# Start-up scale bounds: reordering the PSUM bank 7 matmuls and moving the DVE reads of SPREAD into an earlier step

A Trainium2 kernel in raw Bass, reviewed for correctness before it was run.

## The reference

~~~python
import numpy as np
import jax
import jax.numpy as jnp
def _softmax(x, axis=-1):
    return jax.nn.softmax(x, axis=axis)
def _gelu(x):
    return jax.nn.gelu(x, approximate=True)
def _silu(x):
    return jax.nn.silu(x)
def _sigmoid(x):
    return jax.nn.sigmoid(x)
def _layernorm(x, axis=-1, eps=1e-05):
    m = jnp.mean(x, axis=axis, keepdims=True)
    v = jnp.var(x, axis=axis, keepdims=True)
    return (x - m) / jnp.sqrt(v + eps)
def _scatter_add(tgt, idx, src, axis=0):
    return tgt.at[idx].add(src)
def _segment_sum(src, seg, n):
    return jax.ops.segment_sum(src, seg, n)
kernel_name = 'mk_vit_tower_d1_tok_img512_r4_1c4fde'
def setup_inputs(seed: int=0):
    np.random.seed(seed)
    _w = jnp.asarray
    def _rec_inputs():
        import jax
        import jax.numpy as jnp
        _rk = jax.random.key(seed)
        x = 7.22013e-05 + 1.00017 * jax.random.normal(jax.random.fold_in(_rk, 1), (8, 512, 64, 2), jnp.float32)
        return x
    x = _rec_inputs()
    def _L0_tok_setup():
        import jax, jax.numpy as jnp
        import numpy as np
        B, L, C = (8, 512, 64)
        D = C // 8
        def _attn(q, k, v, scale):
            scores = jnp.einsum('bld,bmd->blm', q, k) / scale
            w = jax.nn.softmax(scores, axis=-1)
            return jnp.einsum('blm,bmd->bld', w, v)
        key = jax.random.key(seed)
        ks = jax.random.split(key, 16)
        he = lambda k, cin, cout: jax.random.normal(k, (cin, cout), jnp.float32) * np.sqrt(2.0 / cin)
        inp = {'x': jax.random.normal(ks[0], (B, L, C, 2), jnp.float32)}
        dims = [D, D, C, D, D, C, D, D, C, D, D, C]
        for i, dout in enumerate(dims):
            inp[f'w{i + 1}'] = he(ks[i + 1], C, dout)
        inp['alpha'] = jnp.zeros((1,), jnp.float32)
        inp['gamma'] = jnp.zeros((1,), jnp.float32)
        return inp
    _L0_tok_all = _L0_tok_setup()
    _L0_tok_in = {k: v for k, v in _L0_tok_all.items() if k in ('w1', 'w2', 'w3', 'w4', 'w5', 'w6', 'w7', 'w8', 'w9', 'w10', 'w11', 'w12', 'alpha', 'gamma')}
    del _L0_tok_all
    def _L0_attn_setup():
        import jax, jax.numpy as jnp
        import numpy as np
        LEAK = 0.95
        SPECTRAL_RADIUS = 1.2
        SPARSITY = 0.1
        EPS_LN = 1e-05
        def _ln(x, g, b):
            m = jnp.mean(x, axis=-1, keepdims=True)
            v = jnp.var(x, axis=-1, keepdims=True)
            return (x - m) / jnp.sqrt(v + EPS_LN) * g + b
        key = jax.random.key(seed)
        ks = jax.random.split(key, 12)
        Bsz, S, D, H = (8, 512, 128, 256)
        x = jax.random.normal(ks[0], (Bsz, S, D), jnp.float32)
        W_in = jax.random.uniform(ks[1], (H, D), jnp.float32, -1.0, 1.0) / jnp.sqrt(D)
        W_res = jax.random.normal(ks[2], (H, H), jnp.float32)
        mask = (jax.random.uniform(ks[3], (H, H)) > SPARSITY).astype(jnp.float32)
        W_res = W_res * mask
        est_radius = jnp.sqrt(H * (1.0 - SPARSITY))
        W_res = W_res * (SPECTRAL_RADIUS / est_radius)
        A = -jnp.ones((H,), jnp.float32) * 10.0
        W_B = jax.random.normal(ks[4], (H, D), jnp.float32) / jnp.sqrt(D)
        w_delta = jax.random.normal(ks[5], (D,), jnp.float32) / jnp.sqrt(D)
        b_delta = jnp.zeros((), jnp.float32)
        ro_g = jnp.ones((H,), jnp.float32)
        ro_b = jnp.zeros((H,), jnp.float32)
        W_ro = jax.random.normal(ks[6], (D, H), jnp.float32) / jnp.sqrt(H)
        b_ro = jnp.zeros((D,), jnp.float32)
        W_gate = jax.random.normal(ks[7], (D, D), jnp.float32) / jnp.sqrt(D)
        b_gate = jnp.zeros((D,), jnp.float32)
        norm_g = jnp.ones((D,), jnp.float32)
        norm_b = jnp.zeros((D,), jnp.float32)
        return {'x': x, 'norm_g': norm_g, 'norm_b': norm_b, 'W_in': W_in, 'W_res': W_res, 'A': A, 'W_B': W_B, 'w_delta': w_delta, 'b_delta': b_delta, 'ro_g': ro_g, 'ro_b': ro_b, 'W_ro': W_ro, 'b_ro': b_ro, 'W_gate': W_gate, 'b_gate': b_gate}
    _L0_attn_all = _L0_attn_setup()
    _L0_attn_in = {k: v for k, v in _L0_attn_all.items() if k in ('norm_g', 'norm_b', 'W_in', 'W_res', 'A', 'W_B', 'w_delta', 'b_delta', 'ro_g', 'ro_b', 'W_ro', 'b_ro', 'W_gate', 'b_gate')}
    del _L0_attn_all
    def _L0_ffn_setup():
        import jax, jax.numpy as jnp
        import numpy as np
        MARK_AX, OP_ADD, OP_SUB = (0, 1, 2)
        ALU_LO, ALU_HI = (16, 32)
        AX_CARRY_LO, AX_CARRY_HI = (48, 64)
        OPCODE_BASE = 80
        OUTPUT_LO, OUTPUT_HI, CARRY = (128, 144, 160)
        NIB_A, NIB_B, OP_START = (0, 1, 10)
        RESULT, CARRY_OUT = (100, 101)
        GE_POS, GE_DIM = (8, 160)
        OPC_ADD, OPC_SUB = (25, 26)
        B, S, D = (8, 1024, 128)
        def _decode_nibble(x, base):
            return jnp.argmax(x[..., base:base + 16] > 0.5, axis=-1).astype(x.dtype)
        def _pipeline(h, W, b):
            for i in range(3):
                h = jnp.einsum('bspd,od->bspo', h, W[i]) + b[i]
                if i < 2:
                    h = jax.nn.relu(h)
            return h
        key = jax.random.key(seed)
        kx, k1, k2, k3, k4 = jax.random.split(key, 5)
        x_bd = jax.random.uniform(kx, (B, S, D), dtype=jnp.float32)
        Wa = jax.random.normal(k1, (3, GE_DIM, GE_DIM), dtype=jnp.float32) * 0.05
        ba = jax.random.normal(k2, (3, GE_DIM), dtype=jnp.float32) * 0.05
        Ws = jax.random.normal(k3, (3, GE_DIM, GE_DIM), dtype=jnp.float32) * 0.05
        bs = jax.random.normal(k4, (3, GE_DIM), dtype=jnp.float32) * 0.05
        return {'x_bd': x_bd, 'Wa': Wa, 'ba': ba, 'Ws': Ws, 'bs': bs}
    _L0_ffn_all = _L0_ffn_setup()
    _L0_ffn_in = {k: v for k, v in _L0_ffn_all.items() if k in ('Wa', 'ba', 'Ws', 'bs')}
    del _L0_ffn_all
    return {'x': x, 'L0_tok_w1': _L0_tok_in['w1'], 'L0_tok_w2': _L0_tok_in['w2'], 'L0_tok_w3': _L0_tok_in['w3'], 'L0_tok_w4': _L0_tok_in['w4'], 'L0_tok_w5': _L0_tok_in['w5'], 'L0_tok_w6': _L0_tok_in['w6'], 'L0_tok_w7': _L0_tok_in['w7'], 'L0_tok_w8': _L0_tok_in['w8'], 'L0_tok_w9': _L0_tok_in['w9'], 'L0_tok_w10': _L0_tok_in['w10'], 'L0_tok_w11': _L0_tok_in['w11'], 'L0_tok_w12': _L0_tok_in['w12'], 'L0_tok_alpha': _L0_tok_in['alpha'], 'L0_tok_gamma': _L0_tok_in['gamma'], 'L0_attn_norm_g': _L0_attn_in['norm_g'], 'L0_attn_norm_b': _L0_attn_in['norm_b'], 'L0_attn_W_in': _L0_attn_in['W_in'], 'L0_attn_W_res': _L0_attn_in['W_res'], 'L0_attn_A': _L0_attn_in['A'], 'L0_attn_W_B': _L0_attn_in['W_B'], 'L0_attn_w_delta': _L0_attn_in['w_delta'], 'L0_attn_b_delta': _L0_attn_in['b_delta'], 'L0_attn_ro_g': _L0_attn_in['ro_g'], 'L0_attn_ro_b': _L0_attn_in['ro_b'], 'L0_attn_W_ro': _L0_attn_in['W_ro'], 'L0_attn_b_ro': _L0_attn_in['b_ro'], 'L0_attn_W_gate': _L0_attn_in['W_gate'], 'L0_attn_b_gate': _L0_attn_in['b_gate'], 'L0_ffn_Wa': _L0_ffn_in['Wa'], 'L0_ffn_ba': _L0_ffn_in['ba'], 'L0_ffn_Ws': _L0_ffn_in['Ws'], 'L0_ffn_bs': _L0_ffn_in['bs']}
def reference(x, L0_tok_w1, L0_tok_w2, L0_tok_w3, L0_tok_w4, L0_tok_w5, L0_tok_w6, L0_tok_w7, L0_tok_w8, L0_tok_w9, L0_tok_w10, L0_tok_w11, L0_tok_w12, L0_tok_alpha, L0_tok_gamma, L0_attn_norm_g, L0_attn_norm_b, L0_attn_W_in, L0_attn_W_res, L0_attn_A, L0_attn_W_B, L0_attn_w_delta, L0_attn_b_delta, L0_attn_ro_g, L0_attn_ro_b, L0_attn_W_ro, L0_attn_b_ro, L0_attn_W_gate, L0_attn_b_gate, L0_ffn_Wa, L0_ffn_ba, L0_ffn_Ws, L0_ffn_bs):
    import jax
    import jax.numpy as jnp
    def _L0_tok_ref(x, w1, w2, w3, w4, w5, w6, w7, w8, w9, w10, w11, w12, alpha, gamma):
        import jax, jax.numpy as jnp
        import numpy as np
        B, L, C = (8, 512, 64)
        D = C // 8
        def _attn(q, k, v, scale):
            scores = jnp.einsum('bld,bmd->blm', q, k) / scale
            w = jax.nn.softmax(scores, axis=-1)
            return jnp.einsum('blm,bmd->bld', w, v)
        ecg = x[:, :, :, 0]
        pcg = x[:, :, :, 1]
        proj = lambda f, w: jnp.einsum('blc,cd->bld', f, w)
        scale = jnp.sqrt(jnp.asarray(D, x.dtype))
        qkv_ecg_intra = _attn(proj(ecg, w1), proj(ecg, w2), proj(ecg, w3), scale)
        qkv_ecg_inter = _attn(proj(ecg, w4), proj(pcg, w5), proj(pcg, w6), scale)
        ecg_out = qkv_ecg_inter + alpha * qkv_ecg_intra
        qkv_pcg_intra = _attn(proj(pcg, w7), proj(pcg, w8), proj(pcg, w9), scale)
        qkv_pcg_inter = _attn(proj(pcg, w10), proj(ecg, w11), proj(ecg, w12), scale)
        pcg_out = qkv_pcg_inter + gamma * qkv_pcg_intra
        return jnp.concatenate([ecg_out, pcg_out], axis=-1)
    def _L0_attn_ref(x, norm_g, norm_b, W_in, W_res, A, W_B, w_delta, b_delta, ro_g, ro_b, W_ro, b_ro, W_gate, b_gate):
        import jax, jax.numpy as jnp
        import numpy as np
        LEAK = 0.95
        SPECTRAL_RADIUS = 1.2
        SPARSITY = 0.1
        EPS_LN = 1e-05
        def _ln(x, g, b):
            m = jnp.mean(x, axis=-1, keepdims=True)
            v = jnp.var(x, axis=-1, keepdims=True)
            return (x - m) / jnp.sqrt(v + EPS_LN) * g + b
        Bsz, S, D = x.shape
        H = W_in.shape[0]
        x_norm = _ln(x, norm_g, norm_b)
        xin = jnp.einsum('bsd,hd->sbh', x_norm, W_in)
        h0 = jnp.zeros((Bsz, H), x.dtype)
        def res_step(prev, xt):
            new = jnp.tanh(xt + prev @ W_res.T)
            new = LEAK * new + (1.0 - LEAK) * prev
            return (new, new)
        _, res_states = jax.lax.scan(res_step, h0, xin)
        res_states = jnp.swapaxes(res_states, 0, 1)
        def readout(s):
            return jax.nn.gelu(_ln(s, ro_g, ro_b) @ W_ro.T + b_ro, approximate=False)
        reservoir_out = readout(res_states)
        Bm = jnp.einsum('bsd,hd->bsh', x_norm, W_B)
        delta = jax.nn.softplus(jnp.einsum('bsd,d->bs', x_norm, w_delta) + b_delta)
        A_bar = jnp.exp(A * delta[..., None])
        B_bar = Bm * (1.0 - A_bar) / (A + 1e-08)
        def ssm_step(prev, ab_bb):
            ab, bb = ab_bb
            h = ab * prev + bb
            return (h, h)
        _, ssm_states = jax.lax.scan(ssm_step, h0, (jnp.swapaxes(A_bar, 0, 1), jnp.swapaxes(B_bar, 0, 1)))
        ssm_states = jnp.swapaxes(ssm_states, 0, 1)
        ssm_out = readout(ssm_states)
        gate = jax.nn.sigmoid(x @ W_gate.T + b_gate)
        return reservoir_out * gate + ssm_out * (1.0 - gate)
    def _L0_ffn_ref(x_bd, Wa, ba, Ws, bs):
        import jax, jax.numpy as jnp
        import numpy as np
        MARK_AX, OP_ADD, OP_SUB = (0, 1, 2)
        ALU_LO, ALU_HI = (16, 32)
        AX_CARRY_LO, AX_CARRY_HI = (48, 64)
        OPCODE_BASE = 80
        OUTPUT_LO, OUTPUT_HI, CARRY = (128, 144, 160)
        NIB_A, NIB_B, OP_START = (0, 1, 10)
        RESULT, CARRY_OUT = (100, 101)
        GE_POS, GE_DIM = (8, 160)
        OPC_ADD, OPC_SUB = (25, 26)
        B, S, D = (8, 1024, 128)
        def _decode_nibble(x, base):
            return jnp.argmax(x[..., base:base + 16] > 0.5, axis=-1).astype(x.dtype)
        def _pipeline(h, W, b):
            for i in range(3):
                h = jnp.einsum('bspd,od->bspo', h, W[i]) + b[i]
                if i < 2:
                    h = jax.nn.relu(h)
            return h
        x = x_bd
        Bsz, seq, _ = x.shape
        x_ge = jnp.zeros((Bsz, seq, GE_POS, GE_DIM), dtype=x.dtype)
        x_ge = x_ge.at[..., 0, NIB_A].set(_decode_nibble(x, ALU_LO))
        x_ge = x_ge.at[..., 1, NIB_A].set(_decode_nibble(x, ALU_HI))
        x_ge = x_ge.at[..., 0, NIB_B].set(_decode_nibble(x, AX_CARRY_LO))
        x_ge = x_ge.at[..., 1, NIB_B].set(_decode_nibble(x, AX_CARRY_HI))
        x_ge = x_ge.at[..., :, OP_START + OPC_ADD].set(x[..., OPCODE_BASE + OPC_ADD][..., None])
        x_ge = x_ge.at[..., :, OP_START + OPC_SUB].set(x[..., OPCODE_BASE + OPC_SUB][..., None])
        mark = x[..., MARK_AX] > 0.5
        m_add = mark & (x[..., OP_ADD] > 0.5)
        m_sub = mark & ~(x[..., OP_ADD] > 0.5) & (x[..., OP_SUB] > 0.5)
        active = (m_add | m_sub).astype(x.dtype)
        y_add = _pipeline(x_ge, Wa, ba)
        y_sub = _pipeline(x_ge, Ws, bs)
        y = jnp.where(m_add[..., None, None], y_add, jnp.where(m_sub[..., None, None], y_sub, x_ge))
        res_lo = jnp.clip(jnp.round(y[..., 0, RESULT]), 0, 15).astype(jnp.int32)
        res_hi = jnp.clip(jnp.round(y[..., 1, RESULT]), 0, 15).astype(jnp.int32)
        oh_lo = jax.nn.one_hot(res_lo, 16, dtype=x.dtype) * active[..., None]
        oh_hi = jax.nn.one_hot(res_hi, 16, dtype=x.dtype) * active[..., None]
        carry = (jnp.round(y[..., 1, CARRY_OUT]) > 0.5).astype(x.dtype) * active
        out = x
        out = out.at[..., OUTPUT_LO:OUTPUT_LO + 16].add(2.0 * oh_lo)
        out = out.at[..., OUTPUT_HI:OUTPUT_HI + 16].add(2.0 * oh_hi)
        out = out.at[..., CARRY].add(carry)
        return out
    h = _L0_tok_ref(x, L0_tok_w1, L0_tok_w2, L0_tok_w3, L0_tok_w4, L0_tok_w5, L0_tok_w6, L0_tok_w7, L0_tok_w8, L0_tok_w9, L0_tok_w10, L0_tok_w11, L0_tok_w12, L0_tok_alpha, L0_tok_gamma)
    h = h + _L0_attn_ref(_layernorm(h, axis=-1), L0_attn_norm_g, L0_attn_norm_b, L0_attn_W_in, L0_attn_W_res, L0_attn_A, L0_attn_W_B, L0_attn_w_delta, L0_attn_b_delta, L0_attn_ro_g, L0_attn_ro_b, L0_attn_W_ro, L0_attn_b_ro, L0_attn_W_gate, L0_attn_b_gate)
    h = h + _L0_ffn_ref(_layernorm(h, axis=-1), L0_ffn_Wa, L0_ffn_ba, L0_ffn_Ws, L0_ffn_bs)
    return h
_drawn_inputs = setup_inputs
def setup_inputs(seed=0):
    import zlib
    import numpy as np
    out = dict(_drawn_inputs(seed))
    spreads = {'L0_attn_norm_g': (1.0, 0.2),
     'L0_attn_norm_b': (0.0, 0.1),
     'L0_attn_A': (-10.0, 0.2),
     'L0_attn_ro_g': (1.0, 0.2),
     'L0_attn_ro_b': (0.0, 0.1),
     'L0_attn_b_ro': (0.0, 0.1),
     'L0_attn_b_gate': (0.0, 0.31)}
    factors = {}
    for name, (base, spread) in spreads.items():
        noise = np.random.default_rng([zlib.crc32(name.encode()), seed]).standard_normal(out[name].shape)
        drawn = base * np.exp(spread * noise) if base else spread * noise
        out[name] = jnp.asarray(drawn.astype(out[name].dtype))
    for name, factor in factors.items():
        out[name] = (out[name] * factor).astype(out[name].dtype)
    return out
~~~

## The kernel before

This version failed with a data race:

~~~text
PsumBankConflict: PSUM bank conflict (core 0): PE WRITE(PS) and the earlier DVE READ(PS) both use PSUM bank 7, partitions 0-31, and nothing orders them: the earlier instruction is DVE instruction #23 and engine PE is only synchronized with DVE instructions through #22. Two engines may not access one 2048-byte PSUM bank within the same 32-partition quadrant at the same time, reads included and whether or not their bytes overlap (here partitions 0-127 on DVE and 0-127 on PE): the bank is one single-ported RAM per partition and the hardware does not arbitrate. On trn2 the NEFF runs to completion and NRT reports TRAINIUM_NC_ERROR_TYPE_PSUM_COLLISION (NRT_EXEC_COMPLETED_WITH_ERR, code 1004), a colliding read can return corrupted data and a colliding Activation or DVE write is mostly dropped; measured for every pairing of a PE write, an Activation read or write and a DVE read or write in one block, clean across quadrants and across banks. Order the two with a semaphore wait, or put them on different banks. (neuron-cc's scheduler fences such pairs, in a pass concourse does not run; Tile serializes the accesses to each PSUM bank.)
[cut]
~~~

Parts that the change does not touch are left out, as marked.

~~~python
from contextlib import ExitStack
import numpy as np
import concourse.bass as bass
from concourse import mybir
F32 = mybir.dt.float32
F16 = mybir.dt.float16
BF16 = mybir.dt.bfloat16
I32 = mybir.dt.int32
ALU = mybir.AluOpType
ACT = mybir.ActivationFunctionType
AX_X = mybir.AxisListType.X
B, L, C = 8, 512, 64
D = C // 8
P = 128
NA = 4
NQ = L // P
NT = NQ * B
H = 256
NH = H // P
STEPS = 16
BODIES = L // STEPS
SB = STEPS * B
AHEAD = 9
ROW = P // NA
STACK = 2
PV = C + 2
VW = PV + C
LEAK, KEEP = 0.95, 1.0 - 0.95
EPS = 1e-5
GATE_AT = NH * H + 2 * H + NH * P
COLS_AT = GATE_AT + P + 1
MATS = COLS_AT + 3 * NH + 3
ROWS = H + 2 * P + 3
REGIONS = 4
WEIGHT_UP = 128.0
CARRY_UP = 1024.0
NORM_MAX = 12.0
SHIFT = 24.0
SHIFT_UP = 16384.0
QKV_UP = 8192.0
def build(nc, x, w_wall, w_mats, w_rows, out):
    ctx = ExitStack()
    with ctx:
        def sb(name, shape, dt=F32):
            return ctx.enter_context(nc.sbuf_tensor(name, shape, dt))
        def sem(name):
            return ctx.enter_context(nc.semaphore(name))
# ... lines 48 to 61 left out
        a_row, b_ro_row, b_gate_row = rows[:, 0:H], rows[:, H:H + P], rows[:, H + P:H + 2 * P]
        b_delta_col, alpha_col, gamma_col = (rows[:, H + 2 * P + n:H + 2 * P + n + 1] for n in range(3))
        ro_tmp = sb("ro_tmp", [P, H])
        inv_a = sb("inv_a", [P, H])
# ... lines 66 to 82 left out
        SSM_LEN = NH * (NQ + 1) * B * P
# ... lines 84 to 117 left out
        x_hat = sb("x_hat", [P, P])
        x_hat_t = sb("x_hat_t", [P, P])
        gate_pre = sb("gate_pre", [P, P])
        h_all = sb("h_all", [P, NT, P])
        gate_all = sb("gate_all", [P, NT, P])
        xn = sb("xn", [P, B + L * B])
        xd = sb("xd", [P, 2 * P * B])
        z_all = sb("z_all", [P, NT])
        y16 = sb("y16", [P, NH * B], F16)
        y_lo = sb("y_lo", [P, NH * B], F16)
        kp16 = sb("kp16", [P, NH * B], F16)
        kp_lo = sb("kp_lo", [P, NH * B], F16)
        carry_id = sb("carry_id", [P, P], F16)
        keep_row = sb("keep_row", [P, P])
        delta = sb("delta", [P, NT])
        sp_tmp = sb("sp_tmp", [P, 2, NT])
        r_mv = sb("r_mv", [P, 2, 2])
        r_st = sb("r_st", [P, 2, 6])
        r_eps = sb("r_eps", [P, 2])
        r_var = sb("r_var", [P, 2])
        r_dev = sb("r_dev", [P, 2, 2])
        ln_st = sb("ln_st", [P, 6])
        ln_mv = sb("ln_mv", [P, 2, 2])
        ln_small = sb("ln_small", [P, 2, 3])
        ssm = keep[:, 0:SSM_LEN].rearrange("p (m q n) -> p m q n", m=NH, q=NQ + 1)
        ssm_b_bar = keep[:, SSM_LEN:SSM_LEN + 2 * P].rearrange("p (s n) -> p s n", s=2)
        r_pre = k32[:, 0:4 * P].rearrange("p (e r n) -> p e r n", e=2, r=2)
        r_act = k32[:, 512:512 + 4 * P].rearrange("p (e r n) -> p e r n", e=2, r=2)
        r_diff = k32[:, 1024:1024 + P]
        r_base = k32[:, 1152:1152 + P]
        PS = ctx.enter_context(nc.psum_tensor("PS", [P, 8, 512], F32))
        PRE = [PS[:, i, :].rearrange("p (r m t b) -> p r m t b", r=REGIONS, m=NH, b=B) for i in range(2)]
        X = [PS[:, 2 + a, :] for a in range(NA)]
        TURNED16 = X[0].bitcast(F16)[:, 0:P]
        OUT = PS[:, 6, 0:NA * PV].rearrange("p (a w) -> p a w", a=NA)
        MISC = PS[:, 7, :]
        SPREAD = MISC[:, 288:292]
        wall_loaded = sem("wall_loaded")
        mats_loaded = sem("mats_loaded")
        rows_loaded = sem("rows_loaded")
        x_loaded = [sem(f"x_loaded_{b}") for b in range(B)]
        const_ready = sem("const_ready")
        ballast_ready = sem("ballast_ready")
        bounds_turned = sem("bounds_turned")
        bounds_spread = sem("bounds_spread")
        dve_seq = sem("dve_seq")
        zeros_ready = sem("zeros_ready")
        amax_ready = sem("amax_ready")
        bounds_ready = sem("bounds_ready")
        mix_ready = sem("mix_ready")
        ro_scaled = sem("ro_scaled")
        ro_summed = sem("ro_summed")
        hi_made = sem("hi_made")
        wt_ready = sem("wt_ready")
        cvec_ready = sem("cvec_ready")
        z_bias_ready = sem("z_bias_ready")
        walls_squared = sem("walls_squared")
        walls_summed = sem("walls_summed")
        squared = sem("squared")
        energy_summed = sem("energy_summed")
        sc_step = sem("sc_step")
        sc_root = sem("sc_root")
        scaled = sem("scaled")
        projected = sem("projected")
        rounded_ready = sem("rounded_ready")
        stacked = sem("stacked")
        scored = sem("scored")
        top_ready = sem("top_ready")
        shift_made = sem("shift_made")
        shift_ready = sem("shift_ready")
        shift_turned = sem("shift_turned")
        q_ready = sem("q_ready")
        turned_ready = sem("turned_ready")
        prob_ready = sem("prob_ready")
        prob_lo_ready = sem("prob_lo_ready")
        pv_done = sem("pv_done")
        o_ready = sem("o_ready")
        inv_ready = sem("inv_ready")
        coef_ready = sem("coef_ready")
        sum_a = sem("sum_a")
        h_ready = sem("h_ready")
        stat_a = sem("stat_a")
        stat_ready = sem("stat_ready")
        norm_step = sem("norm_step")
        norm_ready = sem("norm_ready")
        gscale_ready = sem("gscale_ready")
        hat_ready = sem("hat_ready")
        hat_turned = sem("hat_turned")
        hat_copied = sem("hat_copied")
        xn_ready = sem("xn_ready")
        gated = sem("gated")
        gate_raw = sem("gate_raw")
        gate_ready = sem("gate_ready")
        pre_ready = sem("pre_ready")
        xd_ready = sem("xd_ready")
        y16_ready = sem("y16_ready")
        acted = sem("acted")
        kp_ready = sem("kp_ready")
        lo_ready = sem("lo_ready")
        kp_lo_ready = sem("kp_lo_ready")
        sigma_ready = sem("sigma_ready")
# ... lines 219 to 250 left out
        FREE, TWO_FREE, FOUR_FREE, EIGHT_FREE, ROWS_FREE = 1, 2, 4, 8, NH * B
# ... lines 252 to 267 left out
        FIRST_DECAY = NT - AHEAD + 1
        FIRST_READ = FIRST_DECAY + 2
        LAGS = 5
        IN_SCAN = (BODIES - FIRST_READ) * 4
# ... lines 272 to 299 left out
        def _(pool):
# ... lines 301 to 329 left out
            def work(p, j):
# ... lines 331 to 336 left out
                if p == 21:
# ... lines 338 to 341 left out
                    o4 = o_mul[:, :, :].rearrange("p (g k) c -> p g k c", k=2)
                    g.tensor_tensor(h_all[:, j, :].rearrange("p (g c) -> p g c", c=C), o4[:, :, 0, :], o4[:, :, 1, :], ALU.add
                                    ).then_inc(h_ready, 1)
                if p == 23:
# ... lines 346 to 352 left out
                    if j > 1:
                        pool.wait_ge(gate_raw, j - 1)
                    step(g.tensor_scalar(small[:, s, 0:1], var, 1.0 + EPS, EPS * EPS, ALU.mult, ALU.add), 1)
                    g.tensor_tensor(small[:, s, 1:2], small[:, s, 0:1], minus_half[:, :], ALU.pow).then_inc(norm_ready, 1)
                    step(g.tensor_tensor(small[:, s, 2:3], var, eps_col[:, :], ALU.add), 2)
                    step(g.tensor_tensor(small[:, s, 3:4], small[:, s, 2:3], minus_half[:, :], ALU.pow), 3)
                    pool.wait_ge(norm_ready, j + 1)
# ... lines 360 to 370 left out
            def readout(u, n, e, active, fed, kept_bodies, alone=False):
                if 4 in active and u == (3 if alone else 0):
# ... lines 373 to 375 left out
                    res = gate_all[:, bass.ds(j, 1), :].rearrange("p o n -> p (o n)")
                    g.tensor_tensor(res, res, h_all[:, bass.ds(j, 1), :].rearrange("p o n -> p (o n)"), ALU.add
                                    ).then_inc(r_out, 1)
                if 2 in active and u == 1 and not alone:
# ... lines 380 to 383 left out
                    g.tensor_tensor(r_diff, r_act[:, e, 0, :], r_act[:, e, 1, :], ALU.subtract).then_inc(r_diff_ready, 1)
                    g.tensor_tensor(r_base, r_act[:, e, 1, :], now, ALU.add).then_inc(r_base_ready, 1)
                if 3 in active and u == (3 if alone else 2):
                    j = n - 3
# ... lines 388 to 390 left out
                    g.tensor_tensor(ln_small[:, s, 2:3], ln_mv[:, s, 0:1], minus_one[:, :], ALU.mult)
                    g.tensor_tensor(ln_small[:, s, 0:1], ln_mv[:, s, 1:2], eps_col[:, :], ALU.add).then_inc(ln_var_ready, 1)
                    pool.wait_ge(ln_var_ready, j + 1)
                    g.tensor_tensor(ln_small[:, s, 1:2], ln_small[:, s, 0:1], minus_half[:, :], ALU.pow
# ... lines 395 to 398 left out
                if 1 in active and u == 2:
                    j = n - 1
                    pool.wait_ge(r_stats, j + 1)
                    g.tensor_tensor(r_var[:, :], r_mv[:, :, 1:2].rearrange("p r o -> p (r o)"), r_eps[:, :], ALU.add
                                    ).then_inc(r_var_ready, 1)
                    pool.wait_ge(r_var_ready, j + 1)
# ... lines 405 to 407 left out
                if 2 in active and u == 2 and not alone:
# ... lines 409 to 417 left out
                    pool.sem_inc(pool_waited, 1)
                    g.tensor_tensor(now, r_base, r_diff, ALU.add).then_inc(h2_ready, 1)
            pool.wait_ge(h_ready, NT)
            pool.wait_ge(k_cols_free, 1)
# ... lines 422 to 551 left out
        def _(dve):
            v = nc.vector
            n = [0]
            def seq(i):
                n[0] += 1
                i.then_inc(dve_seq, 1)
                dve.wait_ge(dve_seq, n[0])
            def patterns():
# ... lines 560 to 562 left out
                for k, (row, size) in enumerate(((STACK + 2 * D, D), (STACK + D, D), (0, STACK))):
                    v.reduce_sum(picked[:, k, :], at[:, :, row:row + size], AX_X)
                seq(v.tensor_scalar(picks[:, 0, 0, 0:1], ident[:, 0:1], 1.0, None, ALU.mult))
                seq(v.reduce_sum(pat[:, :], picked[:, :, :], AX_X))
                v.tensor_scalar(sign[:, :], pat[:, 0:2], 2.0, -1.0, ALU.mult, ALU.add)
                seq(v.tensor_scalar(k_bias[:, :], pat[:, 2:3], SHIFT_UP, None, ALU.mult))
            def wall_norms():
                dve.wait_ge(wall_loaded, 16)
                v.tensor_tensor(wall_sq, wall[:, :], wall[:, :], ALU.mult).then_inc(walls_squared, 1)
                dve.wait_ge(mats_loaded, 16)
                seq(v.tensor_scalar(res_abs, res_raw, -1.0, None, ALU.mult))
                seq(v.tensor_tensor(res_abs, res_abs, res_raw, ALU.max))
                v.reduce_max(setup[:, 16:17], res_abs, AX_X)
                dve.wait_ge(walls_summed, 1)
                seq(v.reduce_max(col_max[:, :], X[0], AX_X))
            def scales(first, last, group):
                size = last - first
# ... lines 580 to 582 left out
                dve.wait_ge(sc_root, group + 1)
                seq(v.tensor_scalar(s_col[:, at].bitcast(I32), s_two[:, at].bitcast(I32), 0x7F800000, None, ALU.bitwise_and))
                seq(v.tensor_scalar(s_col[:, at], s_col[:, at], QKV_UP, None, ALU.mult))
                v.reciprocal(inv_s[:, at], s_col[:, at])
                for k in range(2):
                    v.tensor_scalar(sign_s[:, k, at], s_col[:, at], sign[:, k:k + 1], None, ALU.mult)
                    v.tensor_scalar(pick_s[:, k, at], s_col[:, at], pat[:, k:k + 1], None, ALU.mult)
                seq(v.tensor_tensor(s_two[:, at], s_col[:, at], s_col[:, at], ALU.mult))
                v.tensor_scalar(shift_col[:, at], s_two[:, at], SHIFT / SHIFT_UP, None, ALU.mult)
                v.scalar_tensor_tensor(e_col[:, at], inv_s[:, at], float(D) ** -0.5, inv_s[:, at], ALU.mult, ALU.mult
                                       ).then_inc(scaled, 1)
            def stack(b, k):
                n_ = b * 4 + k
                dve.wait_ge(rounded_ready, n_ + 1)
                if k < 2:
                    out_, exact = (q_stack, k_stack)[k][:, b, :], pick_s[:, k, b:b + 1]
                    v.scalar_tensor_tensor(out_, PS[:, n_ % 2, :], exact, rounded[:, k, :], ALU.mult, ALU.subtract).then_inc(stacked, 1)
                else:
                    vals = values[:, b * NQ + 2 * (k - 2):b * NQ + 2 * (k - 2) + 2, :, :].rearrange("p n a w -> p (n a) w")
                    v.scalar_tensor_tensor(vals[:, :, PV:VW], PS[:, n_ % 2, :].rearrange("p (a c) -> p a c", c=C), s_col[:, b:b + 1],
                                           vals[:, :, 0:C], ALU.mult, ALU.subtract).then_inc(stacked, 1)
            def weight_bounds():
                seq(v.tensor_scalar(ro_tmp[:, :], in_raw, -1.0, None, ALU.mult))
                seq(v.tensor_tensor(ro_tmp[:, :], ro_tmp[:, :], in_raw, ALU.max))
                v.reduce_max(setup[:, 17:18], ro_tmp[:, :], AX_X)
                seq(v.tensor_scalar(setup[:, 20:22], cols[:, 0:2], -1.0, None, ALU.mult))
                seq(v.tensor_tensor(setup[:, 20:22], setup[:, 20:22], cols[:, 0:2], ALU.max))
                v.scalar_tensor_tensor(setup[:, 18:19], setup[:, 20:21], NORM_MAX, setup[:, 21:22], ALU.mult, ALU.add
                                       ).then_inc(bounds_ready, 1)
                v.tensor_tensor(setup[:, 11:12], cols[:, 1:2], cols[:, 2:3], ALU.mult).then_inc(cvec_ready, 1)
                dve.wait_ge(bounds_turned, 1)
                seq(v.reduce_max(bound_max[0:3, :], X[1][0:3, 0:P], AX_X))
                v.tensor_scalar(bound_diag[0:3, :], ident[0:3, 0:3], bound_max[0:3, :], None, ALU.mult).then_inc(amax_ready, 1)
            def prepare_weights():
                dve.wait_ge(rows_loaded, 16)
                seq(v.tensor_scalar(inv_a[:, :], a_row, 1e-8, None, ALU.add))
                seq(v.reciprocal(inv_a[:, :], inv_a[:, :]))
                v.scalar_tensor_tensor(b_t[:, :], b_raw, -1.0, inv_a[:, :], ALU.mult, ALU.mult)
                for m in range(NH):
                    last = v.tensor_scalar(ro_s[:, m, :], ro_raw[:, m, :], ro_g_cols[:, m:m + 1], None, ALU.mult)
                last.then_inc(ro_scaled, 1)
                v.tensor_tensor(gate_t[:, P:P + 1], cols[:, 0:1], cols[:, 2:3], ALU.mult)
                v.tensor_copy(mix[:, 0:1], alpha_col)
                v.tensor_copy(mix[:, 2:3], gamma_col)
                v.memset(mix[:, 1:2], 1.0)
                seq(v.memset(mix[:, 3:4], 1.0))
                v.memset(y16[:, :], 0.0).then_inc(y16_ready, 1)
                v.memset(y_lo[:, :], 0.0).then_inc(lo_ready, 1)
                v.memset(kp16[:, :], 0.0).then_inc(kp_ready, 1)
                v.memset(kp_lo[:, :], 0.0).then_inc(kp_lo_ready, 1)
            def mixes():
                dve.wait_ge(scaled, 2)
                dve.wait_ge(const_ready, 3)
                for b in range(B):
                    last = v.tensor_scalar(mix_s[:, b, :], mix[:, :], inv_s[:, b:b + 1], None, ALU.mult)
                last.then_inc(mix_ready, 1)
            def weight_scales():
                dve.wait_ge(bounds_spread, 1)
                seq(v.tensor_copy(setup[:, 19:22], SPREAD[:, 0:3]))
                v.tensor_tensor(setup[:, 12:13], SPREAD[:, 3:4], b_delta_col, ALU.add).then_inc(z_bias_ready, 1)
                seq(v.tensor_tensor(setup[:, 22:23], setup[:, 20:21], setup[:, 21:22], ALU.mult))
                seq(v.scalar_tensor_tensor(setup[:, 22:23], setup[:, 22:23], P / H, setup[:, 19:20], ALU.mult, ALU.add))
                seq(v.tensor_scalar(setup[:, 22:23], setup[:, 22:23], 2.0 ** -100, None, ALU.max))
                seq(v.scalar_tensor_tensor(setup[:, 4:5], setup[:, 22:23], 2.0 ** -12, setup[:, 19:20], ALU.mult, ALU.max))
                for one in (setup[:, 4:5], setup[:, 22:23]):
                    seq(v.tensor_scalar(one.bitcast(I32), one.bitcast(I32), 0x7F800000, None, ALU.bitwise_and))
                v.reciprocal(setup[:, 5:6], setup[:, 4:5])
                seq(v.reciprocal(setup[:, 23:24], setup[:, 22:23]))
                v.tensor_scalar(setup[:, 6:7], setup[:, 5:6], WEIGHT_UP * LEAK, None, ALU.mult)
                v.tensor_scalar(setup[:, 7:8], setup[:, 4:5], 1.0 / WEIGHT_UP, None, ALU.mult)
                v.tensor_scalar(setup[:, 8:9], setup[:, 5:6], WEIGHT_UP, None, ALU.mult)
                seq(v.tensor_scalar(setup[:, 25:26], setup[:, 22:23], WEIGHT_UP / CARRY_UP, None, ALU.mult))
                seq(v.tensor_scalar(setup[:, 25:26], setup[:, 25:26], setup[:, 5:6], None, ALU.mult))
                seq(v.tensor_scalar(setup[:, 24:25], setup[:, 23:24], CARRY_UP * KEEP, None, ALU.mult))
                seq(v.tensor_scalar(setup[:, 24:25], setup[:, 24:25], setup[:, 7:8], None, ALU.mult))
            def weight_parts():
                v.tensor_scalar(carry_id[:, :], ident[:, :], setup[:, 25:26], None, ALU.mult)
                hi, lo = (one[:, :, :].rearrange("p k m -> p (k m)") for one in (res_hi, res_lo))
                v.tensor_scalar(hi, res_raw, setup[:, 6:7], None, ALU.mult).then_inc(hi_made, 1)
                v.tensor_scalar(in_t[:, :], in_raw, setup[:, 8:9], None, ALU.mult)
                dve.wait_ge(hi_made, 1)
                v.scalar_tensor_tensor(lo, res_raw, setup[:, 6:7], hi, ALU.mult, ALU.subtract).then_inc(wt_ready, 1)
            def readout_weights():
                dve.wait_ge(projected, 4 * B)
                v.memset(ys[:, :, 0:1], 0.0)
                dve.wait_ge(ro_summed, 1)
                for m in range(NH):
                    v.tensor_copy(ro_pair[:, m, 0:P], ident[:, :])
                    v.scalar_tensor_tensor(ro_pair[:, m, P:2 * P], PS[:, 0, 0:P], -1.0 / H, ro_s[:, m, :], ALU.mult, ALU.add)
                v.tensor_tensor(ro_row[:, :], PS[:, 0, P:2 * P], b_ro_row, ALU.add).then_inc(wt_ready, 1)
            def work(p, j):
                b, q, s = j % B, j // B, j % 2
                a = of_a(p, *((1, 2) if alone(j) else (0, 1)))
                if a is not None:
                    dve.wait_ge(scored, j * NA + a + 1)
                    v.reduce_max(top[:, a:a + 1], X[a], AX_X).then_inc(top_ready, 1)
                if p == (8 if alone(j) else 4):
                    if j > 0:
                        dve.wait_ge(shift_turned, j)
                    dve.wait_ge(top_ready, j * NA + NA)
                    rows4 = shift_rows[:, :].rearrange("p (a r) -> p a r", a=NA)
                    hi = rows4[:, :, 0:1].rearrange("p a o -> p (a o)")
                    v.tensor_scalar(hi, top[:, :], 1.0 / SHIFT_UP, shift_col[:, b:b + 1], ALU.mult, ALU.subtract)
                    v.tensor_scalar(shift_raw[:, :], top[:, :], 1.0 / SHIFT_UP, shift_col[:, b:b + 1], ALU.mult, ALU.subtract
                                    ).then_inc(shift_made, 1)
                    dve.wait_ge(shift_made, j + 1)
                    v.tensor_tensor(rows4[:, :, 1:2].rearrange("p a o -> p (a o)"), shift_raw[:, :], hi, ALU.subtract
                                    ).then_inc(shift_ready, 1)
                if p == (8 if alone(j) else 6):
                    dve.wait_ge(shift_turned, j + 1)
                    v.tensor_tensor(q_tile[:, :], TURNED16, q_stack[:, b, q * P:q * P + P], ALU.add).then_inc(q_ready, 1)
                if p == 21:
                    dve.wait_ge(o_ready, j + 1)
# ... lines 696 to 718 left out
                if p == 27:
                    dst = xn[:, B:].rearrange("p (q t b) -> p q t b", q=NQ, b=B)
                    v.tensor_scalar(dst[:, q, :, b], MISC[:, 0:P], cols[:, 0:1], cols[:, 1:2], ALU.mult, ALU.add).then_inc(xn_ready, 1)
                if p == 28:
                    now, last = (one.rearrange("p (q t b) -> p q t b", q=NQ, b=B)[:, q, :, b] for one in (xn[:, B:], xn[:, 0:L * B]))
                    dst = xd[:, :].rearrange("p (q t b) -> p q t b", q=2, b=B)
                    dve.wait_ge(xn_ready, j + 1)
                    v.scalar_tensor_tensor(dst[:, q % 2, :, b], last, -KEEP, now, ALU.mult, ALU.add).then_inc(xd_ready, 1)
                if p == 29:
                    dve.wait_ge(gated, j + 1)
                    dve.wait_ge(gscale_ready, j + 1)
                    if j > 0:
                        dve.wait_ge(gate_ready, j)
                    v.tensor_copy(z_all[:, j:j + 1], MISC[:, P:P + 1])
                    v.scalar_tensor_tensor(gate_pre[:, :], MISC[:, 0:P], small[:, s, 5:6], b_gate_row, ALU.mult, ALU.add
                                           ).then_inc(gate_raw, 1)
            def scan(t, i, r):
                n = i * STEPS + (t + 1)
                dve.wait_ge(acted, n)
                v.tensor_tensor(y_lo[:, :], ys[:, :, bass.ds(i * STEPS + (1 + t), 1)].rearrange("p n o -> p (n o)"), y16[:, :],
                                ALU.subtract).then_inc(lo_ready, 1)
                dve.wait_ge(kp_ready, n + 1)
                v.scalar_tensor_tensor(kp_lo[:, :].rearrange("p (m b) -> p m b", m=NH), PRE[t % 2][:, r, :, t // 2, :], setup[:, 24:25],
                                       kp16[:, :].rearrange("p (m b) -> p m b", m=NH), ALU.mult, ALU.subtract
                                       ).then_inc(kp_lo_ready, 1)
            def sigma_row(m, j, at, size, done):
                col = tile_q(j) * P + at
                row = ys[:, bass.ds(m * B + j % B, 1), bass.ds(col + 1, size)].rearrange("p o n -> p (o n)")
                v.tensor_tensor_scan(row, keep_row[:, 0:size], row, ys[:, bass.ds(m * B + j % B, 1), bass.ds(col, 1)]
                                     .rearrange("p o n -> p (o n)"), ALU.mult, ALU.add).then_inc(done, 1)
            def sigma(t, i):
                at = (1, 5) if i >= FIRST_DECAY else (8, 15)
                if i >= B and t in at:
                    dve.wait_ge(sigma_ready, (i - B - B) * NH + NH + ROWS_FREE)
                    sigma_row(at.index(t), i - B, 0, P, sigma_ready)
                if i >= BODIES - NQ and t in (3, 7, 11, 15):
                    n = (i - (BODIES - NQ)) * 4 + t // 4
                    sigma_row(n % NH, NT - B + n // NH, 0, P // 2, sigma_half)
            patterns()
            wall_norms()
            weight_bounds()
            scales(0, 2, 0)
            for k in range(4):
                stack(0, k)
            for j in range(AHEAD):
                for p in range(STEPS):
                    if j == 0 and p == 4:
                        scales(2, B, 1)
                    if j == 0 and p == 14:
                        mixes()
                    if j == 0 and p == 12:
                        prepare_weights()
                        weight_scales()
                    if j == 2 and p == 14:
                        weight_parts()
                    if j == AHEAD - 2 and p == 6:
                        readout_weights()
                    if p in (2, 5, 9, 10) and j + 1 < B:
                        stack(j + 1, (2, 5, 9, 10).index(p))
                    tiles_at(work, p, j)
            for i in range(FIRST_DECAY):
                for t in range(STEPS):
                    scan(t, i, i % REGIONS)
                    sigma(t, i)
                    tiles_at(work, t, i + AHEAD)
            def ssm_row(s, c):
                at = bass.ds((c % 2) * 4 * P + (s % 4) * P, P)
                return ssm[:, s // 4, bass.ds(half_q(c) + 1, 1), at].rearrange("p o n -> p (o n)")
            def feed(s, c):
                if s > 0:
                    recur(s - 1, c)
                elif not (isinstance(c, int) and c == 0):
                    recur(7, c - 1)
                dve.wait_ge(ssm_fed, c * 8 + s + 1)
                v.scalar_tensor_tensor(ssm_b_bar[:, s % 2, :], ssm_row(s, c), 1.0, PS[:, 6 + s % 2, 0:P],
                                       ALU.subtract, ALU.mult).then_inc(ssm_scaled, 1)
            def recur(s, c):
                m, k = s // 4, s % 4
                n = c * 8 + s
                row = ssm_row(s, c)
                dve.wait_ge(ssm_scaled, n + 1)
                dve.wait_ge(ssm_done, n - 7 + EIGHT_FREE)
                v.tensor_tensor_scan(row, row, ssm_b_bar[:, s % 2, :],
                                     ssm[:, m, bass.ds(half_q(c), 1), bass.ds((c % 2) * 4 * P + k * P + P - 1, 1)
                                         ].rearrange("p o n -> p (o n)"), ALU.mult, ALU.add).then_inc(ssm_done, 1)
            def blend(j, e):
                now = h_all[:, bass.ds(j, 1), :].rearrange("p o n -> p (o n)")
                dve.wait_ge(r_gelu, j + 1 + TWO_FREE)
                dve.wait_ge(h2_ready, j + TWO_FREE)
                v.tensor_tensor(r_diff, r_act[:, e, 0, :], r_act[:, e, 1, :], ALU.subtract).then_inc(r_diff_ready, 1)
                v.tensor_tensor(r_base, r_act[:, e, 1, :], now, ALU.add).then_inc(r_base_ready, 1)
                dve.wait_ge(r_diff_ready, j + 1)
                dve.wait_ge(gate_scaled, j + 1)
                v.tensor_tensor(r_diff, r_diff, gate_all[:, bass.ds(j, 1), :].rearrange("p o n -> p (o n)"), ALU.mult
                                ).then_inc(r_blend, 1)
                dve.wait_ge(r_blend, j + 1)
                dve.wait_ge(r_base_ready, j + 1)
                v.tensor_tensor(now, r_base, r_diff, ALU.add).then_inc(h2_ready, 1)
            def readout(u, n, e, active, fed, kept_bodies, alone=False):
                if 0 in active and alone and n >= NT - B and u < NH:
# ... lines 819 to 845 left out
                if 1 in active and u == 3:
# ... lines 847 to 849 left out
                    for r in range(2):
                        last = v.scalar_tensor_tensor(r_pre[:, 1 - e, r, :], PS[:, read_banks(n - 1, 1 - e) + r, H:H + P],
                                                      r_dev[:, 1 - e, r:r + 1], ro_row[:, :], ALU.mult, ALU.add)
                    last.then_inc(readout_scaled, 1)
            dve.wait_ge(gate_raw, NT)
            seq(v.tensor_scalar(z_all[:, :], z_all[:, :], setup[:, 12:13], None, ALU.add))
            v.tensor_scalar(sp_tmp[:, 1, :], z_all[:, :], -1.0, None, ALU.mult).then_inc(sp_step, 1)
            dve.wait_ge(sp_step, 1)
# ... lines 858 to 860 left out
            dve.wait_ge(sp_step, 3)
            v.tensor_tensor(delta[:, :], delta[:, :], sp_tmp[:, 0, :], ALU.add).then_inc(sp_step, 1)
            dve.wait_ge(pv_done, NA * NT)
            v.memset(ssm[:, :, 0, :].rearrange("p m (b n) -> p m b n", b=B)[:, :, :, P - 1:P], 0.0).then_inc(ssm_zeroed, 1)
# ... lines 865 to 890 left out
        def _(pe):
# ... lines 892 to 988 left out
                pe.wait_ge(kp_ready, n)
                t_.matmul(dst, carry_id[:, :], kp16[:, :].rearrange("p (m b) -> p m b", m=NH), start=False, stop=False,
                          skip_group_check=True)
                pe.wait_ge(lo_ready, n)
                spread_out(res_hi, y_lo)
                pe.wait_ge(kp_lo_ready, n)
                t_.matmul(dst, carry_id[:, :], kp_lo[:, :].rearrange("p (m b) -> p m b", m=NH), start=False, stop=True,
                          skip_group_check=True).then_inc(pre_ready, 1)
            def fill(m, par, i, r):
                src = xd[:, :].rearrange("p (i t two b) -> p i two t b", i=2 * B, two=2, b=B)
                t_.matmul(PRE[par][:, r, m, :, :], in_t[:, m * P:m * P + P],
                          src[:, i % (2 * B), par, :, :],
                          start=r == 0 and m == 0, stop=True, skip_group_check=True)
            def fills(t, i, r):
                later = (r + 1) % REGIONS
                if i == BODIES - 1:
                    return
                if later == 0:
                    if t == 15:
                        fill(0, 0, i + 1, 0)
                        fill(1, 0, i + 1, 0)
                elif 2 <= t <= 5:
                    fill((t - 2) // 2, 1 - t % 2, i + 1, later)
            def scan_body(t, i, r):
                scan(t, i, r)
                if r == 0 and t == 0:
                    fill(0, 1, i, 0)
                    fill(1, 1, i, 0)
                fills(t, i, r)
            def weight_bounds():
                pe.wait_ge(bounds_ready, 1)
                t_.matmul(X[1][0:3, 0:P], setup[:, 16:19], ident[:, :], start=True, stop=True).then_inc(bounds_turned, 1)
                pe.wait_ge(amax_ready, 1)
                pe.wait_ge(cvec_ready, 1)
                t_.matmul(SPREAD[:, 0:3], ones[0:3, :], bound_diag[0:3, :], start=True, stop=True, skip_group_check=True)
                t_.matmul(SPREAD[:, 3:4], ones[:, :], setup[:, 11:12], start=False, stop=True, skip_group_check=True
                          ).then_inc(bounds_spread, 1)
            pe.wait_ge(const_ready, 2)
            pe.wait_ge(ballast_ready, 1)
            for n in range(7):
                keep_clock(X[2])
            pe.wait_ge(walls_squared, 1)
            t_.matmul(X[0], ones[:, :], wall_sq, start=True, stop=True).then_inc(walls_summed, 1)
            project(0, 0)
            project(0, 1)
            sum_energy(0, 2, 0)
            weight_bounds()
            for n in range(10):
                keep_clock(X[2])
            project(0, 2)
            project(0, 3)
            pe.wait_ge(const_ready, 3)
            for j in range(AHEAD):
                for p in range(STEPS):
                    if j == 0 and p == 3:
                        sum_energy(2, B, 1)
                    if j == AHEAD - 2 and p == 1:
                        sum_readout()
                    if p in (1, 3, 5, 7) and j + 1 < B:
                        project(j + 1, (1, 3, 5, 7).index(p))
                    if p in (8, 9, 14, 15) and alone(j):
                        if j > 0:
                            pe.wait_ge(gate_raw, j if p > 13 else j - 1)
                        else:
                            pe.wait_ge(sc_step, 2)
                        keep_clock(MISC, 256)
                        keep_clock(MISC, 256)
                    tiles_at(work, p, j)
            pe.wait_ge(wt_ready, 2)
            pe.wait_ge(xd_ready, B)
            fill(0, 0, 0, 0)
            fill(1, 0, 0, 0)
            for i in range(FIRST_DECAY):
                for t in range(STEPS):
                    if t == 15 and i % REGIONS == REGIONS - 1:
                        pe.wait_ge(xd_ready, min(i + AHEAD, NT))
                    scan_body(t, i, i % REGIONS)
                    tiles_at(work, t, i + AHEAD)
            def feed(s, c):
                m, k = s // 4, s % 4
                pe.wait_ge(ssm_done, c * 8 + (s - 1) + EIGHT_FREE)
                xq = xn[:, B:].rearrange("p (q t b) -> p q b t", q=NQ, b=B)
                t_.matmul(PS[:, 6 + s % 2, 0:P], b_t[:, m * P:m * P + P],
                          xq[:, bass.ds(half_q(c), 1), bass.ds((c % 2) * 4 + k, 1), :].rearrange("p o b t -> p (o b t)"),
                          start=True, stop=True).then_inc(ssm_fed, 1)
            def spread_delta(n):
                c = n // 4
                if c >= 2:
                    pe.wait_ge(decayed, 2 * (c - 2) + 2)
                t_.matmul(PS[:, 4 + c % 2, (n % 4) * P:(n % 4) * P + P], delta[:, n:n + 1].to_broadcast([P, P]), ident[:, :],
                          start=True, stop=True).then_inc(spread, 1)
            def read_one(r, m, j, e):
                bank = PS[:, read_banks(j, e) + r, 0:4 * P].rearrange("p (g n) -> p g n", n=P)
                dst = bank[:, 0:3:2, :] if m == 0 else bank[:, 1:3, :]
                src = ys[:, m * B + j % B, 1 + (j // B) * P:1 + (j // B) * P + P] if r == 0 else ssm[:, m, j // B + 1, (j % B) * P:(j % B) * P + P]
                t_.matmul(dst, src, ro_pair[:, m, :].rearrange("p (g n) -> p g n", n=P),
                          start=m == 0, stop=m == NH - 1, skip_group_check=True).then_inc(read_piece, 1)
            def readout(u, n, e, active, fed, kept_bodies, alone=False):
                if 1 in active and u == 0:
                    read_one(1, 1, n - 1, 1 - e)
                if 0 in active and u == 1:
                    pe.wait_ge(sigma_ready, NH * n + NH + ROWS_FREE)
                    if alone and n == IN_SCAN:
                        pe.wait_ge(ssm_scaled, NT * NH)
                    elif alone and n == IN_SCAN + 1:
                        pe.wait_ge(kp_lo_ready, L + 1)
                    else:
                        pe.wait_ge(readout_scaled, n - (3 if alone else 1) + TWO_FREE)
                    keep_clock(PS[:, read_banks(n, e), :])
                    read_one(0, 0, n, e)
                if 0 in active and u == 2:
# ... lines 1100 to 1152 left out
def kernel(**inputs):
# ... lines 1154 to 1158 left out
    aps = [nc.dram_tensor(name, a.shape, mybir.dt.from_np(a.dtype), kind="ExternalInput").ap() for name, a in arrays.items()]
    out = nc.dram_tensor("out", (B, L, 2 * C), F32, kind="ExternalOutput").ap()
# ... lines 1161 to 1164 left out
~~~

## The change

The change removes the bank 7 conflict between the PE matmuls that broadcast the weight bounds and the DVE read of the energy sums. PE now broadcasts the bounds before the first `sum_energy`. A new DVE step, `take_bounds`, copies them and the delta bias out of `SPREAD` early in the first trip. A new semaphore, `bounds_taken`, holds back PE's clock-keeping matmuls on `MISC` and gates `weight_scales`, and replaces `z_bias_ready`.

~~~diff
--- before.py
+++ after.py
@@ -159,8 +159,9 @@
         const_ready = sem("const_ready")
         ballast_ready = sem("ballast_ready")
         bounds_turned = sem("bounds_turned")
         bounds_spread = sem("bounds_spread")
+        bounds_taken = sem("bounds_taken")
         dve_seq = sem("dve_seq")
         zeros_ready = sem("zeros_ready")
         amax_ready = sem("amax_ready")
         bounds_ready = sem("bounds_ready")
@@ -169,9 +170,8 @@
         ro_summed = sem("ro_summed")
         hi_made = sem("hi_made")
         wt_ready = sem("wt_ready")
         cvec_ready = sem("cvec_ready")
-        z_bias_ready = sem("z_bias_ready")
         walls_squared = sem("walls_squared")
         walls_summed = sem("walls_summed")
         squared = sem("squared")
         energy_summed = sem("energy_summed")
@@ -635,13 +635,14 @@
                 dve.wait_ge(const_ready, 3)
                 for b in range(B):
                     last = v.tensor_scalar(mix_s[:, b, :], mix[:, :], inv_s[:, b:b + 1], None, ALU.mult)
                 last.then_inc(mix_ready, 1)
+            def take_bounds():
+                dve.wait_ge(bounds_spread, 1)
+                v.tensor_tensor(setup[:, 12:13], SPREAD[:, 3:4], b_delta_col, ALU.add)
+                v.tensor_copy(setup[:, 19:22], SPREAD[:, 0:3]).then_inc(bounds_taken, 1)
             def weight_scales():
-                dve.wait_ge(bounds_spread, 1)
-                seq(v.tensor_copy(setup[:, 19:22], SPREAD[:, 0:3]))
-                v.tensor_tensor(setup[:, 12:13], SPREAD[:, 3:4], b_delta_col, ALU.add).then_inc(z_bias_ready, 1)
-                seq(v.tensor_tensor(setup[:, 22:23], setup[:, 20:21], setup[:, 21:22], ALU.mult))
+                dve.wait_ge(bounds_taken, 1)
                 seq(v.scalar_tensor_tensor(setup[:, 22:23], setup[:, 22:23], P / H, setup[:, 19:20], ALU.mult, ALU.add))
                 seq(v.tensor_scalar(setup[:, 22:23], setup[:, 22:23], 2.0 ** -100, None, ALU.max))
                 seq(v.scalar_tensor_tensor(setup[:, 4:5], setup[:, 22:23], 2.0 ** -12, setup[:, 19:20], ALU.mult, ALU.max))
                 for one in (setup[:, 4:5], setup[:, 22:23]):
@@ -765,8 +766,10 @@
                     if j == 0 and p == 4:
                         scales(2, B, 1)
                     if j == 0 and p == 14:
                         mixes()
+                    if j == 0 and p == 4:
+                        take_bounds()
                     if j == 0 and p == 12:
                         prepare_weights()
                         weight_scales()
                     if j == 2 and p == 14:
@@ -1030,10 +1033,10 @@
             pe.wait_ge(walls_squared, 1)
             t_.matmul(X[0], ones[:, :], wall_sq, start=True, stop=True).then_inc(walls_summed, 1)
             project(0, 0)
             project(0, 1)
+            weight_bounds()
             sum_energy(0, 2, 0)
-            weight_bounds()
             for n in range(10):
                 keep_clock(X[2])
             project(0, 2)
             project(0, 3)
@@ -1050,8 +1053,9 @@
                         if j > 0:
                             pe.wait_ge(gate_raw, j if p > 13 else j - 1)
                         else:
                             pe.wait_ge(sc_step, 2)
+                            pe.wait_ge(bounds_taken, 1)
                         keep_clock(MISC, 256)
                         keep_clock(MISC, 256)
                     tiles_at(work, p, j)
             pe.wait_ge(wt_ready, 2)
~~~

## The check

The check is the build for the chip, then a run in the instruction-level simulator with its race detector on. The run must end, and the outputs must be finite and agree with the reference within bounds. The ways it can end:

A. it passes
B. a data race: two accesses to the same memory (SBUF, PSUM or DRAM) that nothing orders, a PSUM bank conflict among them
C. a semaphore race: a wait that different increments can meet, or an increment or clear that is not ordered with a wait and can change what the wait sees
D. deadlock or hang: instructions wait on each other for ever, whether the build finds the cycle, the simulator stops, or the run times out
E. NaN or inf turns up in an output or on the way
F. wrong values: finite, but they differ from the reference by more than the check allows
G. a read of memory that was never written or still holds another tile's data, or an access out of bounds
H. the build refuses the kernel: no space, an operand or instruction that the hardware rules do not allow, or a check of the builder such as low-precision accumulation
I. the chip stops the program with an error

## The review, before the run

**The reported conflict.** Before the change, PE ran `sum_energy(0, 2, 0)` and then the `SPREAD` matmuls, which waited only for `amax_ready` and `cvec_ready`. The next DVE instruction is the energy read inside `scales(0, 2, 0)`, which fits DVE #23 following #22. With `weight_bounds()` first, the `SPREAD` write precedes the energy write on PE, and DVE reads energy after its own wait. This pair is closed.

**Other bank 7 pairs.**
- `sum_energy(2, B, 1)` at p=3 follows `project(0, 2)` and `project(0, 3)`. Those reuse banks 0 and 1, so they should wait for `stacked`, which comes after the first energy read. `project` is hidden, so this is inferred.
- `take_bounds` at p=4 is coded after `scales(2, B, 1)`, so PE's second energy write has finished by then.
- The next PE write to the bank is `keep_clock(MISC, 256)` at p=8, behind `pe.wait_ge(bounds_taken, 1)`. The increment sits on the second of the two `SPREAD` reads, so it covers both.
- `keep_clock` names 256 columns and `SPREAD` is 288 to 291. A later `start=True` clears bits there, not data.

**Deadlock.** PE's `weight_bounds` needs `bounds_ready`, `amax_ready` and `cvec_ready`. DVE raises them before `scales(0, 2, 0)`, after needing only `walls_summed` and `bounds_turned` from PE. `bounds_taken` is raised at DVE p=4 and needs nothing from PE at p=8 or later. No cycle is visible.

**Operands of the moved read.** `v.tensor_tensor(setup[:, 12:13], SPREAD[:, 3:4], b_delta_col, ALU.add)` reads `b_delta_col`, a slice of `rows`, which a DMA fills. The only visible DVE wait for that DMA is `dve.wait_ge(rows_loaded, 16)` in `prepare_weights()`, which runs at j=0, p=12. The old add ran in `weight_scales()`, directly after that wait. The new one runs at p=4, eight steps earlier.

The earlier DVE waits are on `const_ready`, `dve_seq`, `wall_loaded`, `mats_loaded`, `walls_summed`, `bounds_turned`, the scale semaphores, `rounded_ready`, `scored` and `bounds_spread`. None names `rows_loaded`. An indirect order could come from another engine that waits for `rows_loaded` before signalling DVE. The visible users of `a_row`, `b_ro_row`, `b_gate_row`, `alpha_col` and `gamma_col` are all on DVE, so that is unlikely. The Trainium skill's page "DMA: Bandwidth & Descriptors" says that only the full completion count shows that a DMA's data has landed. The DMA write to `rows` and this DVE read are therefore unordered, even if the transfer usually lands in time.

**Lost product.** The diff deletes `seq(v.tensor_tensor(setup[:, 22:23], setup[:, 20:21], setup[:, 21:22], ALU.mult))` and does not put it back. The first arithmetic in `weight_scales` now reads `setup[:, 22:23]` as its own input. No visible line writes column 22 earlier: `wall_norms` writes 16, `weight_bounds` writes 17, 18, 20, 21 and 11, and `take_bounds` writes 12 and 19 to 21.

If nothing hidden fills it, the simulator supplies NaN. The mask `0x7F800000` would turn a surviving NaN into inf, and columns 23 to 25 inherit the result. If `setup` were zeroed, column 22 would become just the recurrent bound, without the input term. This happens at p=12, after the unordered read at p=4.

**Smaller points.**
- `z_bias_ready` is gone and no visible line waits for it. A hidden use would be a name error.
- `setup[:, 12:13]` carries no increment, but the following copy does, and DVE waits for it in `weight_scales`. Its late use with `z_all` is safe.
- Shapes of the two moved instructions are unchanged, and each has one PSUM input.

**Least trust:** the `b_delta_col` read in `take_bounds`, then column 22.

Chances: A 2%, B 66%, C 1%, D 2%, E 13%, F 3%, G 10%, H 3%, I 0%.

Forecast: B

## The result

The version failed with a data race.

~~~text
RaceCondition: Single-core race (core 0)
READ(rows) without proper synchronization with prior op WRITE(rows) that updates rows_loaded to 16, but this READ only waited on rows_loaded >= 0. The prior op is SDMA packets on HWDGE queue of Activation (qActDynamicHW) engines 0,1,2,3,4,5,6,7,8,9,10,11,12,13,14,15 (#1 on engine 0).
Prior Instruction I-1863 : ACT DMACopy out=[dt.float32@rows_set:[[515, 128], [1, 515]]] in=[dt.float32@in_rows_set:[[0, 128], [1, 515]]] queue=qActDynamicHW mode=Copy oob_is_err=True cce_op=AluOpType.bypass single_packet=False ant_dge_precooked=True  update:S[rows_loaded]+=16
Current Instruction I-5154 : DVE TensorTensor wait:S[bounds_spread]>=1 out=[dt.float32@setup_set+12:[[32, 128], [1, 1]]] in=[dt.float32@PS_set+3875:[[4096, 128], [1, 1]], dt.float32@rows_set+512:[[515, 128], [1, 1]]] op=AluOpType.add 
~~~

## The repair

A later version passed the same check. Against the failing version:

~~~diff
--- before.py
+++ after.py
@@ -632,22 +632,24 @@
                 v.memset(kp_lo[:, :], 0.0).then_inc(kp_lo_ready, 1)
             def mixes():
                 dve.wait_ge(scaled, 2)
                 dve.wait_ge(const_ready, 3)
                 for b in range(B):
                     last = v.tensor_scalar(mix_s[:, b, :], mix[:, :], inv_s[:, b:b + 1], None, ALU.mult)
                 last.then_inc(mix_ready, 1)
             def take_bounds():
                 dve.wait_ge(bounds_spread, 1)
+                dve.wait_ge(rows_loaded, 16)
                 v.tensor_tensor(setup[:, 12:13], SPREAD[:, 3:4], b_delta_col, ALU.add)
                 v.tensor_copy(setup[:, 19:22], SPREAD[:, 0:3]).then_inc(bounds_taken, 1)
             def weight_scales():
                 dve.wait_ge(bounds_taken, 1)
+                seq(v.tensor_tensor(setup[:, 22:23], setup[:, 20:21], setup[:, 21:22], ALU.mult))
                 seq(v.scalar_tensor_tensor(setup[:, 22:23], setup[:, 22:23], P / H, setup[:, 19:20], ALU.mult, ALU.add))
                 seq(v.tensor_scalar(setup[:, 22:23], setup[:, 22:23], 2.0 ** -100, None, ALU.max))
                 seq(v.scalar_tensor_tensor(setup[:, 4:5], setup[:, 22:23], 2.0 ** -12, setup[:, 19:20], ALU.mult, ALU.max))
                 for one in (setup[:, 4:5], setup[:, 22:23]):
                     seq(v.tensor_scalar(one.bitcast(I32), one.bitcast(I32), 0x7F800000, None, ALU.bitwise_and))
                 v.reciprocal(setup[:, 5:6], setup[:, 4:5])
                 seq(v.reciprocal(setup[:, 23:24], setup[:, 22:23]))
                 v.tensor_scalar(setup[:, 6:7], setup[:, 5:6], WEIGHT_UP * LEAK, None, ALU.mult)
                 v.tensor_scalar(setup[:, 7:8], setup[:, 4:5], 1.0 / WEIGHT_UP, None, ALU.mult)
~~~

## Which parts matter

Each of these was run through the same check:

- only the part of the repair at lines 641 to 641 (from `v.tensor_tensor(setup[:, 12:13], SPREAD[:, 3:4], b_delta_col, ALU.add)`) of the failing version: read memory that it had not written, or went out of bounds ("RuntimeError: Attempt to read data for sbuf tensor setup (id: 16) accessed memory that's uninitialized")
- only the part of the repair at lines 645 to 645 (from `seq(v.scalar_tensor_tensor(setup[:, 22:23], setup[:, 22:23], P / H, se`) of the failing version: failed with a data race, as before

## Why

**The race.** The failing instruction is the first one in `take_bounds`: `v.tensor_tensor(setup[:, 12:13], SPREAD[:, 3:4], b_delta_col, ALU.add)`. The operands in the tool text identify it.

- `PS_set+3875` is 7 × 512 + 291: bank 7, column 291. `SPREAD` starts at column 288, so this is `SPREAD[:, 3:4]`.
- `rows_set+512` is `H + 2 * P` = 256 + 256, the column of `b_delta_col`.
- The output is `setup_set+12`.

`rows` is filled by a DMA on the Activation HWDGE queue that raises `rows_loaded` by 16. The add carries only `wait:S[bounds_spread]>=1`. The tool says that the read "only waited on rows_loaded >= 0", which amounts to no wait for that load at all.

Before the change, the same add stood in `weight_scales()`. That function runs at j=0, p=12, directly after `prepare_weights()`, whose first line is `dve.wait_ge(rows_loaded, 16)`. The DVE stream was therefore already past the load. The change moved the add to `take_bounds()` at j=0, p=4 and left the wait at p=12. The wait that came along, `bounds_spread`, is raised by the second `SPREAD` matmul on PE, and no engine has waited for `rows_loaded` by then, so it orders the `SPREAD` operand but not `b_delta_col`.

**The second fault.** The change also dropped `seq(v.tensor_tensor(setup[:, 22:23], setup[:, 20:21], setup[:, 21:22], ALU.mult))`. The next line, which adds the bound from column 19, reads `setup[:, 22:23]` as its own input. Nothing has written that column by then. This read comes at p=12, later than the unordered read at p=4, so the race was reported first.

**The repair.** Two lines are added, and the part runs separate them.

- `dve.wait_ge(rows_loaded, 16)` in `take_bounds` cures the race. It makes DVE wait for the full completion count before it reads the column, so it is a real ordering and not a silencing of the checker. With this line alone the race is gone and the run stops at an uninitialised read of `setup`.
- The restored product cures that second fault. With this line alone the run fails with the race as before.

Both lines are needed to pass. The rest of the change is kept unaltered in the passing version: `weight_bounds()` ahead of `sum_energy(0, 2, 0)`, the `bounds_taken` semaphore, PE's wait on it before `keep_clock(MISC, 256)`, and the removal of `z_bias_ready`. None of it is at fault. The bank 7 conflict that it was written to remove does not come back.

**Not settled.** The uninitialised-read message names `setup` but no column. Column 22 follows from the product being the only line still missing in that run. Whether the `rows` transfer had in fact landed when DVE read it is not shown. What the new wait costs in time is not shown either.

## On a chip

The missing order is real on a chip: the Trainium skill's page "DMA: Bandwidth & Descriptors" says that only the full completion count shows that a DMA's data has landed. If the add ran before that data had landed, the bias in `setup[:, 12:13]` would take stale bytes of `rows` and carry them into `z_all`. How often the load would really be that late was not measured.

## The review in hindsight

The forecast was right, and it named the failing instruction. The deciding step was to take the moved add, list each operand, and ask which wait covered it: "The only visible DVE wait for that DMA is `dve.wait_ge(rows_loaded, 16)` in `prepare_weights()`, which runs at j=0, p=12." The review then judged an indirect order through another engine unlikely, because the visible users of the other `rows` slices are all on DVE. The comparison of p=4 with p=12 then set the race ahead of the missing product.

The review also found the second fault. It gave its outcome as "the simulator supplies NaN", with E at 13% and G at 10%. The run with only the wait added stopped on a read of uninitialised memory, so G was the better second letter. This did not affect the forecast.

The review left open whether a hidden line used `z_bias_ready`. The passing version does without that semaphore, so this risk was empty.

## What to carry to other kernels

When an instruction is moved earlier in one engine's stream, list every operand and find the wait that covers each at the new place. A wait that now comes after it in the stream no longer protects it, and the semaphore that motivated the move may order only one operand. When a move rewrites a run of lines, also check that every value read afterwards still has a writer: here one dropped product left a column that nothing had written. A first failure can hide a second, so a repair of the reported line alone may not be enough.
